# A change to a kernel

A Trainium2 kernel in raw Bass. Each change is traced through the code before it is run; then its result is given, and at the end why.

## The inputs

From the reference program:

~~~python
kernel_name = 'mk_macaron_d1_jaxref_r8_5e8370'
_drawn_inputs = setup_inputs
def setup_inputs(seed: int=0):
    np.random.seed(seed)
    _w = jnp.asarray
    def _L0_attn_setup():
        import jax, jax.numpy as jnp
        import numpy as np
        B, T, D, H = (4, 256, 128, 16)
        E = D // H
        DH = D // 4
        key = jax.random.key(seed)
        ks = jax.random.split(key, 9)
        s = D ** (-0.5)
        return {'x': jax.random.normal(ks[0], (B, T, D), jnp.float32), 'q_w': jax.random.normal(ks[1], (D, D), jnp.float32) * s, 'k_w': jax.random.normal(ks[2], (D, D), jnp.float32) * s, 'v_w': jax.random.normal(ks[3], (D, D), jnp.float32) * s, 'o_w': jax.random.normal(ks[4], (D, D), jnp.float32) * s, 'cs_w1': jax.random.normal(ks[5], (DH, D), jnp.float32) * s, 'cs_b1': jnp.zeros((DH,), jnp.float32), 'cs_w2': jax.random.normal(ks[6], (H, DH), jnp.float32) * DH ** (-0.5), 'cs_b2': jnp.zeros((H,), jnp.float32), 'decay_params': jax.random.normal(ks[7], (H, E), jnp.float32) + 3.0}
    _L0_attn_in = _L0_attn_setup()
    def _L0_ffn_setup():
        import jax, jax.numpy as jnp
        import numpy as np
        def _binarize(w):
            alpha = jax.lax.stop_gradient(jnp.mean(jnp.abs(w), axis=1, keepdims=True))
            bw = alpha * jnp.sign(w)
            return w + jax.lax.stop_gradient(bw - w)
        key = jax.random.key(seed)
        k1, k2, k3, k4, k5 = jax.random.split(key, 5)
        D, H = (128, 512)
        x = jax.random.normal(k1, (64, 196, D), dtype=jnp.float32)
        w1 = jax.random.normal(k2, (H, D), dtype=jnp.float32) * 0.02
        b1 = jax.random.normal(k3, (H,), dtype=jnp.float32) * 0.02
        w2 = jax.random.normal(k4, (D, H), dtype=jnp.float32) * 0.02
        b2 = jax.random.normal(k5, (D,), dtype=jnp.float32) * 0.02
        return {'x': x, 'w1': w1, 'b1': b1, 'w2': w2, 'b2': b2}
    _L0_ffn_in = _L0_ffn_setup()
    _d = {'L0_attn_x': _L0_attn_in['x'], 'L0_attn_q_w': _L0_attn_in['q_w'], 'L0_attn_k_w': _L0_attn_in['k_w'], 'L0_attn_v_w': _L0_attn_in['v_w'], 'L0_attn_o_w': _L0_attn_in['o_w'], 'L0_attn_cs_w1': _L0_attn_in['cs_w1'], 'L0_attn_cs_b1': _L0_attn_in['cs_b1'], 'L0_attn_cs_w2': _L0_attn_in['cs_w2'], 'L0_attn_cs_b2': _L0_attn_in['cs_b2'], 'L0_attn_decay_params': _L0_attn_in['decay_params'], 'L0_ffn_w1': _L0_ffn_in['w1'], 'L0_ffn_b1': _L0_ffn_in['b1'], 'L0_ffn_w2': _L0_ffn_in['w2'], 'L0_ffn_b2': _L0_ffn_in['b2']}
    _x0 = _d['L0_attn_x']
    _d['L0_attn_x'] = jax.random.normal(jax.random.fold_in(jax.random.key(seed), 1), (32, 256, 128), dtype=_x0.dtype)
    del _x0
    return _d
def setup_inputs(seed=0):
    import zlib
    import numpy as np
    out = dict(_drawn_inputs(seed))
    spreads = {'L0_attn_cs_b1': (0.0, 0.419), 'L0_attn_cs_b2': (0.0, 0.1)}
    factors = {'L0_ffn_b1': 8.0, 'L0_ffn_b2': 4.233}
    for name, (base, spread) in spreads.items():
        noise = np.random.default_rng([zlib.crc32(name.encode()), seed]).standard_normal(out[name].shape)
        drawn = base * np.exp(spread * noise) if base else spread * noise
        out[name] = jnp.asarray(drawn.astype(out[name].dtype))
    for name, factor in factors.items():
        out[name] = (out[name] * factor).astype(out[name].dtype)
    return out
~~~

## The kernel

This version passes the check below. Parts that the changes do not touch are left out, as marked.

~~~python
from contextlib import ExitStack
import concourse.bass as bass
from concourse import mybir
F32 = mybir.dt.float32
F32R = mybir.dt.float32r
ALU = mybir.AluOpType
ACT = mybir.ActivationFunctionType
AX_X = mybir.AxisListType.X
P = 128
BANK = 512
EPS = 1e-5
LAM_MAX = 0.9995
def macaron(nc, x, q_w, k_w, v_w, o_w, cs_w1, cs_b1, cs_w2, cs_b2, decay, w1, b1, w2, b2, out):
    SEQS, T, D = x.shape
    HEADS, E = decay.shape
    DH = cs_w1.shape[0]
    HID = w1.shape[0]
    TOKENS = SEQS * T
    BLK = 2 * BANK
    TILES = BLK // P
    NB = TOKENS // BLK
    NJ = HID // P
    assert D == P and HEADS * E == P and BLK % T == 0 and NB % 2 == 0 and NB >= 4 and NJ % 2 == 0 and E % 4 == 0
    LAG = 3
    DOWN_LAG = 3
    NP = 4
    WORK_FFN = (0, NB * (NJ + E))
    WORK_ATTN = NB * NJ
    TURN_ATTN = 2 * NB + 1
    TURN_FFN2 = TURN_ATTN + 5 + 7 * (NB - 1) + 2
    def turn_ffn(phase, n, what):
        if isinstance(n, int) and n == NB - 1 and what == "out":
            return (TURN_ATTN + 1, TURN_FFN2 + 2 * n)[phase]
        return (1, TURN_FFN2)[phase] + 2 * n + {"in": 0, "out": 1}[what]
    TURN_LAST = TURN_FFN2 + 2 * NB - 1
    def turn_first(what):
        return TURN_ATTN + {"q": -1, "k": 0, "v": 2, "c1": 3, "c2": 4}[what]
    def turn_attn(n, what, last=False):
        order = ["in", "out"] if last else ["in", "q", "k", "v", "out", "c1", "c2"]
        return TURN_ATTN + 5 + 7 * n + order.index(what)
    with ExitStack() as ctx:
        def sb(name, shape, dt=F32):
            return ctx.enter_context(nc.sbuf_tensor(name, shape, dt))
        def sem(name):
            return ctx.enter_context(nc.semaphore(name))
        turn = ctx.enter_context(nc.psum_tensor("turn", [P, BLK], F32))
        work = ctx.enter_context(nc.psum_tensor("work", [P, 2, BLK], F32))
        acc = ctx.enter_context(nc.psum_tensor("acc", [P, BLK], F32))
        x_res = sb("x_res", [P, NB * TILES, D])
        xn = sb("xn", [P, 2, TILES, D])
        bn = sb("bn", [P, 2, TILES, 6])
        neg_mean = sb("neg_mean", [P, 2, TILES])
        neg_mean_rstd = sb("neg_mean_rstd", [P, 2, TILES])
        diff = sb("diff", [P, 2, TILES])
        var_eps = sb("var_eps", [P, 2, TILES])
        rstd = sb("rstd", [P, 2, TILES])
# ... lines 57 to 104 left out
        x_load = [sem("x_load_0"), sem("x_load_1")]
# ... lines 106 to 109 left out
        consts = sem("consts")
        prep_dve = sem("prep_dve")
        prep_act = sem("prep_act")
        prep_pe = sem("prep_pe")
        bn_done = sem("bn_done")
        stats_done = sem("stats_done")
        moment_step = sem("moment_step")
        rstd_done = sem("rstd_done")
        shift_done = sem("shift_done")
        xn_done = sem("xn_done")
        turn_filled = sem("turn_filled")
        turn_drained = sem("turn_drained")
        xT_hi_done = sem("xT_hi_done")
        work_filled = sem("work_filled")
        work_drained = sem("work_drained")
        act_hi_done = sem("act_hi_done")
# ... lines 126 to 138 left out
        HALVES = [slice(0, BANK), slice(BANK, BLK)]
        def blocks(eng, body):
            body(0, 0, True, False)
            with eng.Fori(0, (NB - 4) // 2) as i:
                body(i * 2 + 1, 1, False, False)
                body(i * 2 + 2, 0, False, False)
            for n in range(NB - 3, NB):
                body(n, n % 2, False, n == NB - 1)
        block = ctx.enter_context(nc.Block())
        @block.sync
        def _(sp):
            for n in range(NB):
                if n >= 2:
                    sp.wait_ge(x_load[n % 2], 16 * (n // 2))
                sp.dma_start(x_res[:, n * TILES:(n + 1) * TILES, :],
                             x_dram[:, n * TILES:(n + 1) * TILES, :]).then_inc(x_load[n % 2], 16)
            for n in range(NB):
                sp.wait_ge(turn_drained, (turn_ffn(1, n + 1, "out") if n < NB - 1 else TURN_LAST) + 1)
                if n >= 2:
                    sp.wait_ge(x_store[n % 2], 16 * (n // 2))
                sp.dma_start(out_dram[:, n * TILES:(n + 1) * TILES, :],
                             x_res[:, n * TILES:(n + 1) * TILES, :]).then_inc(x_store[n % 2], 16)
            sp.wait_ge(x_store[0], 16 * (NB // 2))
            sp.wait_ge(x_store[1], 16 * (NB // 2))
        @block.gpsimd
        def _(pool):
            nc.gpsimd.memset(minus_half[:], -0.5).then_inc(consts, 1)
            nc.gpsimd.memset(ident[:], 0.0).then_inc(consts, 1)
            pool.wait_ge(consts, 2)
            nc.gpsimd.affine_select(out=ident[:], in_=ident[:], compare_op=ALU.not_equal, fill=1.0, base=0,
                                    pattern=[[-1, P]], channel_multiplier=1).then_inc(consts, 1)
            pool.wait_ge(consts, 3)
            def inverse_std(g, par, for_act=False):
                pool.wait_ge(stats_done, g + 1)
                nc.gpsimd.tensor_tensor(rstd[:, par, :], var_eps[:, par, :], minus_half[:],
                                        ALU.pow).then_inc(rstd_done, 1)
                if for_act:
                    pool.wait_ge(rstd_done, g + 1)
                    nc.gpsimd.tensor_tensor(neg_mean_rstd[:, par, :], neg_mean[:, par, :], rstd[:, par, :],
                                            ALU.mult).then_inc(shift_done, 1)
            inverse_std(0, 0)
            inverse_std(1, 1)
            def ffn(phase):
                def body(n, par, first, last):
                    for j in range(NJ - 1):
                        pool.wait_ge((act_hi_done, dve_hi_done)[j % 2], (phase * NB + n) * (NJ // 2) + j // 2 + 1)
                        nc.gpsimd.tensor_tensor(gelu_lo[:, j, :], gelu[:, j, :], gelu_hi[:, j, :].bitcast(F32),
                                                ALU.subtract).then_inc(pool_lo_done, 1)
                        if j == 1 and not (phase == 1 and isinstance(n, int) and n + 2 >= NB):
                            inverse_std(2 * phase * NB + n + 2, par)
                blocks(pool, body)
            def attn(n, par, first, last):
                for f in range(E):
                    if f == 4:
                        inverse_std(NB + n + 2, par, True)
                    s = n * E + f
                    pool.wait_ge(work_drained, WORK_ATTN + s + 1)
                    if f == 0:
                        pool.wait_ge(turn_drained, (turn_first("q") if first else turn_attn(n - 1, "q")) + 1)
                    if not (first and f < NP):
                        pool.wait_ge(qS_used, s - NP + 1)
                    nc.gpsimd.tensor_tensor(qS[:, f % NP, :], qT[:, par, :], state[:, f % NP, :],
                                            ALU.mult).then_inc(qS_done, 1)
            ffn(0)
            blocks(pool, attn)
            ffn(1)
        @block.scalar
        def _(act):
# ... lines 207 to 215 left out
            for m, (dst, src) in enumerate(loads):
                act.dma_start(dst, src).then_inc(w_ffn_load if m < N_FFN_LOADS else w_attn_load, 16)
            def prep_ffn():
                act.wait_ge(consts, 1)
# ... lines 220 to 233 left out
            def prep_attn():
                act.wait_ge(w_attn_load, 16 * (N_LOADS - N_FFN_LOADS))
                nc.scalar.activation(decay_tanh[:], decay_sb[:], ACT.Tanh, scale=0.5).then_inc(decay_tanh_done, 1)
                nc.scalar.mul(cs_b2_half[:], cs_b2_sb[:], 0.5).then_inc(prep_act, 1)
                act.wait_ge(prep_pe, 2)
                nc.scalar.copy(projT[:].rearrange("p a b -> p (a b)"), acc[:, 0:4 * P]).then_inc(prep_act, 1)
                nc.scalar.copy(v_wT[:].rearrange("p (f h) -> p f h", h=HEADS),
                               acc[:, 2 * P:3 * P].rearrange("p (h f) -> p f h", f=E)).then_inc(prep_act, 1)
                nc.scalar.copy(cs_w1T[:], acc[:, BANK:BANK + DH]).then_inc(prep_act, 1)
                nc.scalar.copy(cs_w2T[:], acc[0:DH, BANK + P:BANK + 2 * P]).then_inc(prep_act, 1)
            def prep_out():
                act.wait_ge(prep_pe, 3)
                nc.scalar.copy(o_wT[:].rearrange("p a b -> p (a b)"), acc[:]).then_inc(prep_act, 1)
                act.wait_ge(prep_dve, PREP_DVE)
            def split_hi(use, par):
                act.wait_ge(turn_filled, use + 1)
                nc.scalar.copy(xT_hi[:, par, :], turn[:]).then_inc(xT_hi_done, 1)
            def keep_xT(use):
                act.wait_ge(turn_filled, use + 1)
                nc.scalar.copy(xT[:], turn[:]).then_inc(turn_drained, 1)
            def result(par, read, count, scale, bias):
                act.wait_ge(read, count)
                if scale is None:
                    nc.scalar.copy(yT[:, par, :], acc[:]).then_inc(yT_done, 1)
                else:
                    nc.scalar.activation(yT[:, par, :], acc[:], ACT.Identity, bias=bias,
                                         scale=scale).then_inc(yT_done, 1)
            def ffn(phase):
                def body(n, par, first, last):
                    for j in range(NJ):
                        s = WORK_FFN[phase] + n * NJ + j
                        act.wait_ge(work_filled, s + 1)
                        if not (phase == 0 and first):
                            act.wait_ge(gelu_used, (phase * NB + n - 1) * NJ + j + 1)
                        nc.scalar.activation(gelu[:, j, :], work[:, j % 2, :], ACT.Gelu,
                                             bias=b1_sb[:, j:j + 1], scale=alpha1[:, j:j + 1]
                                             ).then_inc(work_drained, 1)
                        if phase == 0 and first and j == 0:
                            prep_out()
                        if j == 2 and not first:
                            result(1 - par, gelu_used, (phase * NB + n) * NJ, alpha2_half[:, 0:1], b2_half[:, 0:1])
                        if j % 2 == 0:
                            act.wait_ge(work_drained, s + 1)
                            nc.scalar.copy(gelu_hi[:, j, :], gelu[:, j, :]).then_inc(act_hi_done, 1)
                        if j == 1 and not (phase == 1 and last):
                            use = turn_ffn(phase, n, "in")
                            if last:
                                keep_xT(use)
                            else:
                                split_hi(use, 1 - par)
                        if phase == 0 and last and j >= 2:
                            project(("q", "k")[j - 2], turn_first(("q", "k")[j - 2]), 0, None)
                blocks(act, body)
                if phase == 0:
                    project("v", turn_first("v"), 0, None)
                    project("c1", turn_first("c1"), 0, None)
                result(1, gelu_used, (phase + 1) * NB * NJ, alpha2_half[:, 0:1], b2_half[:, 0:1])
                if phase == 0:
                    project("c2", turn_first("c2"), 0, None)
            def project(what, use, par, n):
                act.wait_ge(turn_filled, use + 1)
                if what == "q":
                    if n is not None and not (isinstance(n, int) and n == 0):
                        act.wait_ge(qS_done, n * E)
                    nc.scalar.copy(qT[:, par, :], turn[:]).then_inc(turn_drained, 1)
                elif what == "k":
                    if n is not None and not (isinstance(n, int) and n == 0):
                        act.wait_ge(kv_done, n * E)
                    nc.scalar.copy(kT[:, par, :], turn[:]).then_inc(turn_drained, 1)
                elif what == "v":
                    for a in (0, 1):
                        ins = nc.scalar.copy(v_parts[0:P // 2, par, a, :], turn[a * P // 2:(a + 1) * P // 2, :])
                    ins.then_inc(v_hi_done, 1)
                elif what == "c1":
                    if n is not None:
                        act.wait_ge(lam_step, 2 * n + 2)
                    nc.scalar.activation(c1, turn[0:DH, :], ACT.Tanh, bias=cs_b1_sb[:, 0:1]
                                         ).then_inc(turn_drained, 1)
                elif what == "c2":
                    nc.scalar.activation(c2[:], turn[:], ACT.Tanh, bias=cs_b2_half[:, 0:1], scale=0.5
                                         ).then_inc(turn_drained, 1)
                    act.wait_ge(turn_drained, use + 1)
                    nc.scalar.activation(c2[:], c2[:], ACT.Identity, bias=lam_base[:, 0:1],
                                         scale=lam_scale[:, 0:1]).then_inc(decay_done, 1)
            def normalise(g, n, par):
                for t in range(TILES):
                    m = n * TILES + t
                    src = x_res[:, m:m + 1, :] if isinstance(m, int) else x_res[:, bass.ds(m, 1), :]
                    ins = nc.scalar.activation(xn[:, par, t, :], src, ACT.Identity,
                                               bias=neg_mean_rstd[:, par, t:t + 1], scale=rstd[:, par, t:t + 1])
                ins.then_inc(xn_done, 1)
            def attn(n, par, first, last):
                for f in range(E):
                    if f == 0:
                        use = turn_attn(n, "in", last)
                        if last:
                            split_hi(use, 1 - par)
                        else:
                            keep_xT(use)
                    if f == 3 and not first:
                        result(1 - par, qS_used, n * E, None, None)
                    if f == 4:
                        act.wait_ge(shift_done, n + 1)
                        act.wait_ge(consts, 3)
                        normalise(NB + n + 2, n + 2 - (NB if isinstance(n, int) and n + 2 >= NB else 0), par)
                    if not last:
                        for at, what in ((1, "q"), (2, "k"), (3, "v"), (5, "c1"), (6, "c2")):
                            if f == at:
                                project(what, turn_attn(n, what), 1 - par, n)
            prep_ffn()
            split_hi(0, 0)
# ... lines 345 to 350 left out
        def _(dve):
            step = [0]
            def prep(ins, wait=True):
                ins.then_inc(prep_dve, 1)
                step[0] += 1
                if wait:
                    dve.wait_ge(prep_dve, step[0])
            def prep_signs():
                dve.wait_ge(w_ffn_load, 16 * N_FFN_LOADS)
                w12 = qS[:, 0, :]
                prep(nc.vector.tensor_scalar(neg12, w12, 0.0, None, ALU.is_lt))
                prep(nc.vector.scalar_tensor_tensor(sign12, w12, 0.0, neg12, ALU.is_gt, ALU.subtract))
            def prep_picks():
                dve.wait_ge(consts, 3)
                for f in range(E):
                    src = ident[:].rearrange("p (h e) -> p h e", e=E)[:, :, f:f + 1].broadcast_to([P, HEADS, E])
                    prep(nc.vector.tensor_copy(pick[:, f, :].rearrange("p (h e) -> p h e", e=E), src), False)
                for g in range(E // 2):
                    hi, lo = (ident[:, o + g * HEADS:o + (g + 1) * HEADS].rearrange("p (h a) -> p h a", a=1)
                              .broadcast_to([P, HEADS, E]) for o in (0, P // 2))
                    prep(nc.vector.tensor_tensor(pick_v[:, g, :].rearrange("p (h e) -> p h e", e=E), hi, lo,
                                                 ALU.add), False)
            def prep_rest():
                prep(nc.vector.tensor_scalar(b2_half[:], b2_sb[:], 0.5, None, ALU.mult), False)
                dve.wait_ge(decay_tanh_done, 1)
                prep(nc.vector.tensor_scalar(decay_tanh[:], decay_tanh[:], 0.5, 0.5, ALU.mult, ALU.add))
                prep(nc.vector.tensor_scalar(lam_scale[:], decay_tanh[:], 0.1, None, ALU.mult), False)
                prep(nc.vector.tensor_scalar(lam_base[:], decay_tanh[:], 1.1, None, ALU.mult), False)
                assert step[0] == PREP_DVE
            def tile_stats(g, n, par, first, count):
                for t in range(first, first + count):
                    ins = nc.vector.bn_stats(bn[:, par, t, :], x_res[:, tile(n, t), :])
                if first + count == TILES:
                    ins.then_inc(bn_done, 1)
            def moments_sum(g, n, par):
                mean_e, mean_o, m2_e, m2_o = (bn[:, par, :, k] for k in (1, 4, 2, 5))
                dve.wait_ge(bn_done, g + 1)
                nc.vector.tensor_tensor(neg_mean[:, par, :], mean_e, mean_o, ALU.add)
                nc.vector.tensor_tensor(diff[:, par, :], mean_e, mean_o, ALU.subtract)
                nc.vector.scalar_tensor_tensor(var_eps[:, par, :], m2_e, EPS * D, m2_o, ALU.add, ALU.add
                                               ).then_inc(moment_step, 1)
            def moments_mean(g, n, par):
                dve.wait_ge(moment_step, 2 * g + 1)
                nc.vector.tensor_scalar(neg_mean[:, par, :], neg_mean[:, par, :], -0.5, None, ALU.mult)
                nc.vector.scalar_tensor_tensor(diff[:, par, :], diff[:, par, :], 0.25, diff[:, par, :],
                                               ALU.mult, ALU.mult).then_inc(moment_step, 1)
            def moments_var(g, n, par):
                dve.wait_ge(moment_step, 2 * g + 2)
                nc.vector.scalar_tensor_tensor(var_eps[:, par, :], var_eps[:, par, :], 1.0 / D, diff[:, par, :],
                                               ALU.mult, ALU.add).then_inc(stats_done, 1)
            def statistics(g, n, par):
                tile_stats(g, n, par, 0, TILES)
                for part in (moments_sum, moments_mean, moments_var):
                    part(g, n, par)
            def normalise(g, n, par):
                dve.wait_ge(rstd_done, g + 1)
                for t in range(TILES):
                    ins = nc.vector.tensor_scalar(xn[:, par, t, :], x_res[:, tile(n, t), :],
                                                  neg_mean[:, par, t:t + 1], rstd[:, par, t:t + 1],
                                                  ALU.add, ALU.mult)
                ins.then_inc(xn_done, 1)
            def tile(n, t):
                return bass.ds(n * TILES + t, 1) if not isinstance(n, int) else slice(n * TILES + t, n * TILES + t + 1)
            def tiles(n):
                return bass.ds(n * TILES, TILES) if not isinstance(n, int) else slice(n * TILES, (n + 1) * TILES)
            def add_result(use, n):
                dve.wait_ge(turn_filled, use + 1)
                nc.vector.tensor_tensor(x_res[:, tiles(n), :], x_res[:, tiles(n), :],
                                        turn[:].rearrange("p (t d) -> p t d", d=D), ALU.add
                                        ).then_inc(turn_drained, 1)
            def split_lo(par, count, hi, lo, hi_done, uses=1):
                dve.wait_ge(hi_done, count)
                nc.vector.tensor_tensor(lo[:, par, :], turn[:], hi[:, par, :].bitcast(F32), ALU.subtract
                                        ).then_inc(turn_drained, uses)
            def split_v_lo(par, count):
                dve.wait_ge(v_hi_done, count)
                for a in (0, 1):
                    ins = nc.vector.tensor_tensor(v_parts[P // 2:P, par, a, :], turn[a * P // 2:(a + 1) * P // 2, :],
                                                  v_parts[0:P // 2, par, a, :].bitcast(F32), ALU.subtract)
                ins.then_inc(turn_drained, 1)
            def gelu_hi_part(phase, n, j):
                dve.wait_ge(work_drained, WORK_FFN[phase] + n * NJ + j + 1)
                nc.vector.tensor_copy(gelu_hi[:, j, :], gelu[:, j, :]).then_inc(dve_hi_done, 1)
            def gelu_lo_part(phase, n):
                j = NJ - 1
                dve.wait_ge(dve_hi_done, (phase * NB + n) * (NJ // 2) + j // 2 + 1)
                nc.vector.tensor_tensor(gelu_lo[:, j, :], gelu[:, j, :], gelu_hi[:, j, :].bitcast(F32), ALU.subtract
                                        ).then_inc(dve_lo_done, 1)
            def next_norm(phase, n, par, part):
                ahead = n + 2
                if isinstance(n, int) and ahead >= NB:
                    ahead -= NB
                    if phase == 2:
                        return
                part(phase * NB + n + 2, ahead, par)
            def ffn(phase):
                def body(n, par, first, last):
                    gelu_hi_part(phase, n, 1)
                    next_norm(2 * phase, n, par, lambda g, m, p: tile_stats(g, m, p, 0, TILES // 2))
                    if not last:
                        split_lo(1 - par, phase * NB + n + 2, xT_hi, xT_lo, xT_hi_done,
                                 2 if phase == 0 and first else 1)
                    next_norm(2 * phase, n, par, lambda g, m, p: tile_stats(g, m, p, TILES // 2, TILES // 2))
                    for part in (moments_sum, moments_mean, moments_var):
                        next_norm(2 * phase, n, par, part)
                    if not (phase == 0 and first):
                        add_result(turn_ffn(phase, n, "out"), NB - 1 if first else n - 1)
                    next_norm(2 * phase, n, par, normalise)
                    gelu_hi_part(phase, n, NJ - 1)
                    gelu_lo_part(phase, n)
                return body
            prep_picks()
            dve.wait_ge(x_load[0], 16)
            statistics(0, 0, 0)
            prep_signs()
            normalise(0, 0, 0)
            dve.wait_ge(x_load[1], 16)
            statistics(1, 1, 1)
            split_lo(0, 1, xT_hi, xT_lo, xT_hi_done)
            normalise(1, 1, 1)
            prep_rest()
            def ffn_first():
                dve.wait_ge(x_load[0], 16 * 2)
                ffn(0)(0, 0, True, False)
                with dve.Fori(0, (NB - 4) // 2) as i:
                    for half in (0, 1):
                        dve.wait_ge(x_load[1 - half], 16 * (i + 2 + half))
                        ffn(0)(i * 2 + 1 + half, 1 - half, False, False)
                for n in range(NB - 3, NB):
                    if n + 2 < NB:
                        dve.wait_ge(x_load[n % 2], 16 * ((n + 2) // 2 + 1))
                    ffn(0)(n, n % 2, False, n == NB - 1)
            def decay_of(par, count, m):
                dve.wait_ge(decay_done, m + 1)
                nc.vector.tensor_scalar(lam[:, par, :], c2[:], LAM_MAX, 0.0, ALU.min, ALU.max
                                        ).then_inc(lam_step, 1)
                dve.wait_ge(lam_step, count + 1)
                nc.vector.memset(lam[:, par, :].rearrange("p (s t) -> p s t", t=T)[:, :, 0:1], 0.0
                                 ).then_inc(lam_step, 1)
            def attn(n, par, first, last):
                for f in range(E):
                    s = WORK_ATTN + n * E + f
                    dve.wait_ge(work_filled, s + 1)
                    nc.vector.tensor_tensor(work[:, f % 2, :], work[:, f % 2, :], kT[:, par, :], ALU.mult
                                            ).then_inc(kv_done, 1)
                    if f < 2:
                        next_norm(1, n, par, lambda g, m, p: tile_stats(g, m, p, f * TILES // 2, TILES // 2))
                    elif f == 2:
                        next_norm(1, n, par, moments_sum)
                        next_norm(1, n, par, moments_mean)
                    elif f == 3:
                        next_norm(1, n, par, moments_var)
                    if f == 0 and not first:
                        decay_of(par, n * 2, n)
                    if not (first and f < NP):
                        dve.wait_ge(qS_done, n * E + f - NP + 1)
                    if f == 0:
                        dve.wait_ge(lam_step, n * 2 + 2)
                    dve.wait_ge(kv_done, n * E + f + 1)
                    nc.vector.tensor_tensor_scan(state[:, f % NP, :], lam[:, par, :], work[:, f % 2, :], 0.0,
                                                 ALU.mult, ALU.add).then_inc(work_drained, 1)
                    if f == 0 and last:
                        split_lo(1 - par, NB + 1, xT_hi, xT_lo, xT_hi_done)
                    if f == 3 and not last:
                        split_v_lo(1 - par, n + 2)
                    if f == 4:
                        add_result(turn_attn(n, "out", last), NB - 1 if first else n - 1)
            ffn_first()
            split_v_lo(0, 1)
            decay_of(0, 0, 0)
            blocks(dve, attn)
            blocks(dve, ffn(1))
            add_result(TURN_LAST, NB - 1)
        @block.tensor
        def _(pe):
            def turn_tiles(dst, src_of, ins_of=None):
                for t in range(TILES):
                    ins = nc.tensor.transpose(dst[:, t * P:(t + 1) * P], src_of(t), ident[:])
                return ins
            def prep_ffn():
                pe.wait_ge(consts, 3)
                pe.wait_ge(prep_dve, SIGNS)
                for j in range(NJ + HID // P):
                    nc.tensor.transpose(work[:, 0, j * P:(j + 1) * P], sign12[:, j * P:(j + 1) * P], ident[:])
                nc.tensor.transpose(work[:, 1, 0:NJ], b1_rows[:], ident[0:NJ, 0:NJ]).then_inc(prep_pe, 1)
            def prep_attn():
                pe.wait_ge(w_attn_load, 16 * (N_LOADS - N_FFN_LOADS))
                for j in range(4):
                    nc.tensor.transpose(acc[:, j * P:(j + 1) * P], proj_sb[:, j, :], ident[:])
                nc.tensor.transpose(acc[:, BANK:BANK + DH], cs_w1_sb[:], ident[0:DH, 0:DH])
                nc.tensor.transpose(acc[0:DH, BANK + P:BANK + 2 * P], cs_w2_sb[:], ident[:]).then_inc(prep_pe, 1)
            def prep_out():
                pe.wait_ge(prep_act, PREP_ACT - 1)
                pe.wait_ge(prep_dve, PICKS)
                for f in range(E):
                    ins = nc.tensor.matmul(acc[:, f * P:(f + 1) * P], pick[:, f, :], projT[:, 3, :],
                                           start=True, stop=True)
                ins.then_inc(prep_pe, 1)
            def turn_in(use, g, par, uses=1):
                pe.wait_ge(xn_done, g + 1)
                if not (isinstance(use, int) and use == 0):
                    pe.wait_ge(turn_drained, use)
                turn_tiles(turn, lambda t: xn[:, par, t, :]).then_inc(turn_filled, uses)
            def turn_out(use, g, par):
                pe.wait_ge(yT_done, g + 1)
                pe.wait_ge(turn_drained, use)
                turn_tiles(turn, lambda t: yT[:, par, t * P:(t + 1) * P]).then_inc(turn_filled, 1)
            def hidden(phase, n, j, par, first):
                s = WORK_FFN[phase] + n * NJ + j
                if not (phase == 0 and first and j < 2):
                    pe.wait_ge(work_drained, s - 1)
                for half in HALVES:
                    w = sign1T[:, j * P:(j + 1) * P]
                    nc.tensor.matmul(work[:, j % 2, half], w, xT_hi[:, par, half], start=True, stop=False)
                    ins = nc.tensor.matmul(work[:, j % 2, half], w, xT_lo[:, par, half], start=False, stop=True)
                ins.then_inc(work_filled, 1)
            def down(phase, n, j, first):
                if j < NJ - 1:
                    pe.wait_ge(pool_lo_done, (phase * NB + n) * (NJ - 1) + j + 1)
                else:
                    pe.wait_ge(dve_lo_done, phase * NB + n + 1)
                if j == 0 and not (phase == 0 and first):
                    pe.wait_ge(yT_done, 2 * phase * NB + n)
                for half in HALVES:
                    w = sign2T[:, j * D:(j + 1) * D]
                    nc.tensor.matmul(acc[:, half], w, gelu_hi[:, j, half], start=(j == 0), stop=False)
                    ins = nc.tensor.matmul(acc[:, half], w, gelu_lo[:, j, half], start=False, stop=(j == NJ - 1))
                ins.then_inc(gelu_used, 1)
            def ffn(phase):
                def body(n, par, first, last):
                    for j in range(NJ):
                        if j == 0:
                            use = (turn_ffn(phase, n - 1, "in") if not first
                                   else 0 if phase == 0 else turn_attn(NB - 1, "in", True))
                            pe.wait_ge(turn_drained, use + 1)
                        hidden(phase, n, j, par, first)
                        if phase == 0 and first and j == 0:
                            prep_out()
                        if phase == 0 and first and j == DOWN_LAG:
                            pe.wait_ge(prep_act, PREP_ACT)
                        if j == 1 and not (phase == 1 and last):
                            turn_in(turn_ffn(phase, n, "in"), 2 * phase * NB + n + 1, 1 - par,
                                    2 if phase == 0 and first else 1)
                        if phase == 0 and last and j >= 2:
                            project(("q", "k")[j - 2], turn_first(("q", "k")[j - 2]))
                        if j >= DOWN_LAG:
                            down(phase, n, j - DOWN_LAG, first)
                        elif not first:
                            down(phase, n - 1, j - DOWN_LAG + NJ, False)
                        if j == NJ - 1 and not (phase == 0 and first):
                            turn_out(turn_ffn(phase, n, "out"), 2 * phase * NB + n - 1, 1 - par)
                blocks(pe, body)
                for m, j in enumerate(range(NJ - DOWN_LAG, NJ)):
                    down(phase, NB - 1, j, False)
                    if phase == 0:
                        project(("v", "c1", "c2")[m], turn_first(("v", "c1", "c2")[m]))
            def project(what, use):
                pe.wait_ge(turn_drained, use)
                w, src, rows = {"q": (projT[:, 0, :], xT, P), "k": (projT[:, 1, :], xT, P),
                                "v": (v_wT[:], xT, P), "c1": (cs_w1T[:], xT, DH),
                                "c2": (cs_w2T[:], c1, P)}[what]
                for half in HALVES:
                    ins = nc.tensor.matmul(turn[0:rows, half], w, src[:, half], start=True, stop=True)
                ins.then_inc(turn_filled, 1)
            def spread_v(n, f, par):
                pe.wait_ge(work_drained, WORK_ATTN + n * E + f - 1)
                for half in HALVES:
                    ins = nc.tensor.matmul(work[:, f % 2, half], pick_v[:, f % (E // 2), :],
                                           v_parts[:, par, f // (E // 2), half], start=True, stop=True)
                ins.then_inc(work_filled, 1)
            def out_proj(n, f):
                pe.wait_ge(qS_done, n * E + f + 1)
                if f == 0:
                    pe.wait_ge(yT_done, NB + n)
                for half in HALVES:
                    ins = nc.tensor.matmul(acc[:, half], o_wT[:, f, :], qS[:, f % NP, half],
                                           start=(f == 0), stop=(f == E - 1))
                ins.then_inc(qS_used, 1)
            def attn(n, par, first, last):
                for f in range(E):
                    if f == 0:
                        pe.wait_ge(turn_drained, (turn_first("v") if first else turn_attn(n - 1, "v")) + 1)
                    spread_v(n, f, par)
                    if f == 0:
                        turn_in(turn_attn(n, "in", last), NB + n + 1, 1 - par)
                    if not last and 1 <= f <= 3:
                        what = ("q", "k", "v")[f - 1]
                        project(what, turn_attn(n, what))
                    if f >= LAG:
                        out_proj(n, f - LAG)
                    elif not first:
                        out_proj(n - 1, f - LAG + E)
                    if f == 4:
                        turn_out(turn_attn(n, "out", last), NB + n - 1, 1 - par)
                    if not last and 5 <= f <= 6:
                        what = ("c1", "c2")[f - 5]
                        project(what, turn_attn(n, what))
            prep_ffn()
            turn_in(0, 0, 0)
            prep_attn()
            pe.wait_ge(prep_act, PREP_FFN)
            ffn(0)
            blocks(pe, attn)
# ... lines 654 to 657 left out
N_LOADS, N_FFN_LOADS = 13, 4
PICKS = 8
SIGNS = PICKS + 4 + 2
PREP_DVE = SIGNS + 4
PREP_FFN = 1 + 4 + 1 + 2 + 3
PREP_ACT = PREP_FFN + 1 + 5
_INS = ["L0_attn_x", "L0_attn_q_w", "L0_attn_k_w", "L0_attn_v_w", "L0_attn_o_w", "L0_attn_cs_w1", "L0_attn_cs_b1",
        "L0_attn_cs_w2", "L0_attn_cs_b2", "L0_attn_decay_params", "L0_ffn_w1", "L0_ffn_b1", "L0_ffn_w2", "L0_ffn_b2"]
def kernel(**inputs):
# ... lines 667 to 672 left out
    for name in _INS:
        a = _np.ascontiguousarray(inputs[name])
        arrays[f"in_{name}"] = a
        args.append(nc.dram_tensor(f"in_{name}", a.shape, _mybir.dt.from_np(a.dtype), kind="ExternalInput").ap())
    shape = arrays["in_L0_attn_x"].shape
    args.append(nc.dram_tensor("out_0", shape, _mybir.dt.float32, kind="ExternalOutput").ap())
# ... lines 679 to 682 left out
~~~

## The check

Each version is built for the chip and then run in the instruction-level simulator with its race detector on. The run must end, and the outputs must be finite and agree with the reference within bounds. A version can fail by a data race, a semaphore race, a deadlock, NaN or inf, wrong values, a read of memory that it has not written, or a refusal by the build. The simulator fills memory that was never written with NaN and refuses most reads of bytes that still belong to an earlier tile.

## Change 1, to the kernel above

~~~diff
--- before.py
+++ after.py
@@ -23,6 +23,7 @@
     assert D == P and HEADS * E == P and BLK % T == 0 and NB % 2 == 0 and NB >= 4 and NJ % 2 == 0 and E % 4 == 0
     LAG = 3
     DOWN_LAG = 3
+    ACT_TILES = 3
     NP = 4
     WORK_FFN = (0, NB * (NJ + E))
     WORK_ATTN = NB * NJ
@@ -116,7 +117,8 @@
         moment_step = sem("moment_step")
         rstd_done = sem("rstd_done")
         shift_done = sem("shift_done")
-        xn_done = sem("xn_done")
+        xn_dve_done = sem("xn_dve_done")
+        xn_act_done = sem("xn_act_done")
         turn_filled = sem("turn_filled")
         turn_drained = sem("turn_drained")
         xT_hi_done = sem("xT_hi_done")
@@ -144,6 +146,17 @@
                 body(i * 2 + 2, 0, False, False)
             for n in range(NB - 3, NB):
                 body(n, n % 2, False, n == NB - 1)
+        def blocks_landed(eng, body):
+            eng.wait_ge(x_load[0], 16 * 2)
+            body(0, 0, True, False)
+            with eng.Fori(0, (NB - 4) // 2) as i:
+                for half in (0, 1):
+                    eng.wait_ge(x_load[1 - half], 16 * (i + 2 + half))
+                    body(i * 2 + 1 + half, 1 - half, False, False)
+            for n in range(NB - 3, NB):
+                if n + 2 < NB:
+                    eng.wait_ge(x_load[n % 2], 16 * ((n + 2) // 2 + 1))
+                body(n, n % 2, False, n == NB - 1)
         block = ctx.enter_context(nc.Block())
         @block.sync
         def _(sp):
@@ -168,14 +181,15 @@
             nc.gpsimd.affine_select(out=ident[:], in_=ident[:], compare_op=ALU.not_equal, fill=1.0, base=0,
                                     pattern=[[-1, P]], channel_multiplier=1).then_inc(consts, 1)
             pool.wait_ge(consts, 3)
-            def inverse_std(g, par, for_act=False):
+            def inverse_std(g, par):
+                if not (isinstance(g, int) and g < 4):
+                    pool.wait_ge(xn_act_done, g - 3)
                 pool.wait_ge(stats_done, g + 1)
                 nc.gpsimd.tensor_tensor(rstd[:, par, :], var_eps[:, par, :], minus_half[:],
                                         ALU.pow).then_inc(rstd_done, 1)
-                if for_act:
-                    pool.wait_ge(rstd_done, g + 1)
-                    nc.gpsimd.tensor_tensor(neg_mean_rstd[:, par, :], neg_mean[:, par, :], rstd[:, par, :],
-                                            ALU.mult).then_inc(shift_done, 1)
+                pool.wait_ge(rstd_done, g + 1)
+                nc.gpsimd.tensor_tensor(neg_mean_rstd[:, par, :], neg_mean[:, par, :], rstd[:, par, :],
+                                        ALU.mult).then_inc(shift_done, 1)
             inverse_std(0, 0)
             inverse_std(1, 1)
             def ffn(phase):
@@ -190,7 +204,7 @@
             def attn(n, par, first, last):
                 for f in range(E):
                     if f == 4:
-                        inverse_std(NB + n + 2, par, True)
+                        inverse_std(NB + n + 2, par)
                     s = n * E + f
                     pool.wait_ge(work_drained, WORK_ATTN + s + 1)
                     if f == 0:
@@ -258,6 +272,20 @@
                 else:
                     nc.scalar.activation(yT[:, par, :], acc[:], ACT.Identity, bias=bias,
                                          scale=scale).then_inc(yT_done, 1)
+            def normalise(phase, n, par, count):
+                ahead = n + 2
+                if isinstance(n, int) and ahead >= NB:
+                    ahead -= NB
+                    if phase == 2:
+                        return
+                act.wait_ge(shift_done, phase * NB + n + 1)
+                act.wait_ge(consts, 3)
+                for t in range(TILES - count, TILES):
+                    m = ahead * TILES + t
+                    src = x_res[:, m:m + 1, :] if isinstance(m, int) else x_res[:, bass.ds(m, 1), :]
+                    ins = nc.scalar.activation(xn[:, par, t, :], src, ACT.Identity,
+                                               bias=neg_mean_rstd[:, par, t:t + 1], scale=rstd[:, par, t:t + 1])
+                ins.then_inc(xn_act_done, 1)
             def ffn(phase):
                 def body(n, par, first, last):
                     for j in range(NJ):
@@ -283,7 +311,12 @@
                                 split_hi(use, 1 - par)
                         if phase == 0 and last and j >= 2:
                             project(("q", "k")[j - 2], turn_first(("q", "k")[j - 2]), 0, None)
-                blocks(act, body)
+                        if j == NJ - 1:
+                            normalise(2 * phase, n, par, ACT_TILES)
+                if phase == 0:
+                    blocks_landed(act, body)
+                else:
+                    blocks(act, body)
                 if phase == 0:
                     project("v", turn_first("v"), 0, None)
                     project("c1", turn_first("c1"), 0, None)
@@ -315,13 +348,6 @@
                     act.wait_ge(turn_drained, use + 1)
                     nc.scalar.activation(c2[:], c2[:], ACT.Identity, bias=lam_base[:, 0:1],
                                          scale=lam_scale[:, 0:1]).then_inc(decay_done, 1)
-            def normalise(g, n, par):
-                for t in range(TILES):
-                    m = n * TILES + t
-                    src = x_res[:, m:m + 1, :] if isinstance(m, int) else x_res[:, bass.ds(m, 1), :]
-                    ins = nc.scalar.activation(xn[:, par, t, :], src, ACT.Identity,
-                                               bias=neg_mean_rstd[:, par, t:t + 1], scale=rstd[:, par, t:t + 1])
-                ins.then_inc(xn_done, 1)
             def attn(n, par, first, last):
                 for f in range(E):
                     if f == 0:
@@ -333,9 +359,7 @@
                     if f == 3 and not first:
                         result(1 - par, qS_used, n * E, None, None)
                     if f == 4:
-                        act.wait_ge(shift_done, n + 1)
-                        act.wait_ge(consts, 3)
-                        normalise(NB + n + 2, n + 2 - (NB if isinstance(n, int) and n + 2 >= NB else 0), par)
+                        normalise(1, n, par, TILES)
                     if not last:
                         for at, what in ((1, "q"), (2, "k"), (3, "v"), (5, "c1"), (6, "c2")):
                             if f == at:
@@ -402,13 +426,13 @@
                 tile_stats(g, n, par, 0, TILES)
                 for part in (moments_sum, moments_mean, moments_var):
                     part(g, n, par)
-            def normalise(g, n, par):
+            def normalise(g, n, par, count=TILES - ACT_TILES):
                 dve.wait_ge(rstd_done, g + 1)
-                for t in range(TILES):
+                for t in range(count):
                     ins = nc.vector.tensor_scalar(xn[:, par, t, :], x_res[:, tile(n, t), :],
                                                   neg_mean[:, par, t:t + 1], rstd[:, par, t:t + 1],
                                                   ALU.add, ALU.mult)
-                ins.then_inc(xn_done, 1)
+                ins.then_inc(xn_dve_done, 1)
             def tile(n, t):
                 return bass.ds(n * TILES + t, 1) if not isinstance(n, int) else slice(n * TILES + t, n * TILES + t + 1)
             def tiles(n):
@@ -446,13 +470,10 @@
             def ffn(phase):
                 def body(n, par, first, last):
                     gelu_hi_part(phase, n, 1)
-                    next_norm(2 * phase, n, par, lambda g, m, p: tile_stats(g, m, p, 0, TILES // 2))
+                    next_norm(2 * phase, n, par, statistics)
                     if not last:
                         split_lo(1 - par, phase * NB + n + 2, xT_hi, xT_lo, xT_hi_done,
                                  2 if phase == 0 and first else 1)
-                    next_norm(2 * phase, n, par, lambda g, m, p: tile_stats(g, m, p, TILES // 2, TILES // 2))
-                    for part in (moments_sum, moments_mean, moments_var):
-                        next_norm(2 * phase, n, par, part)
                     if not (phase == 0 and first):
                         add_result(turn_ffn(phase, n, "out"), NB - 1 if first else n - 1)
                     next_norm(2 * phase, n, par, normalise)
@@ -463,23 +484,12 @@
             dve.wait_ge(x_load[0], 16)
             statistics(0, 0, 0)
             prep_signs()
-            normalise(0, 0, 0)
+            normalise(0, 0, 0, TILES)
             dve.wait_ge(x_load[1], 16)
             statistics(1, 1, 1)
             split_lo(0, 1, xT_hi, xT_lo, xT_hi_done)
-            normalise(1, 1, 1)
+            normalise(1, 1, 1, TILES)
             prep_rest()
-            def ffn_first():
-                dve.wait_ge(x_load[0], 16 * 2)
-                ffn(0)(0, 0, True, False)
-                with dve.Fori(0, (NB - 4) // 2) as i:
-                    for half in (0, 1):
-                        dve.wait_ge(x_load[1 - half], 16 * (i + 2 + half))
-                        ffn(0)(i * 2 + 1 + half, 1 - half, False, False)
-                for n in range(NB - 3, NB):
-                    if n + 2 < NB:
-                        dve.wait_ge(x_load[n % 2], 16 * ((n + 2) // 2 + 1))
-                    ffn(0)(n, n % 2, False, n == NB - 1)
             def decay_of(par, count, m):
                 dve.wait_ge(decay_done, m + 1)
                 nc.vector.tensor_scalar(lam[:, par, :], c2[:], LAM_MAX, 0.0, ALU.min, ALU.max
@@ -515,7 +525,7 @@
                         split_v_lo(1 - par, n + 2)
                     if f == 4:
                         add_result(turn_attn(n, "out", last), NB - 1 if first else n - 1)
-            ffn_first()
+            blocks_landed(dve, ffn(0))
             split_v_lo(0, 1)
             decay_of(0, 0, 0)
             blocks(dve, attn)
@@ -546,8 +556,13 @@
                     ins = nc.tensor.matmul(acc[:, f * P:(f + 1) * P], pick[:, f, :], projT[:, 3, :],
                                            start=True, stop=True)
                 ins.then_inc(prep_pe, 1)
-            def turn_in(use, g, par, uses=1):
-                pe.wait_ge(xn_done, g + 1)
+            def turn_in(use, g, par, uses=1, shared=True, shared_from=0):
+                if isinstance(g, int) and g < 2:
+                    pe.wait_ge(xn_dve_done, g + 1)
+                else:
+                    pe.wait_ge(xn_act_done, g - 1)
+                    if shared:
+                        pe.wait_ge(xn_dve_done, g + 1 - shared_from)
                 if not (isinstance(use, int) and use == 0):
                     pe.wait_ge(turn_drained, use)
                 turn_tiles(turn, lambda t: xn[:, par, t, :]).then_inc(turn_filled, uses)
@@ -590,7 +605,8 @@
                             pe.wait_ge(prep_act, PREP_ACT)
                         if j == 1 and not (phase == 1 and last):
                             turn_in(turn_ffn(phase, n, "in"), 2 * phase * NB + n + 1, 1 - par,
-                                    2 if phase == 0 and first else 1)
+                                    2 if phase == 0 and first else 1,
+                                    shared=not (phase == 1 and first), shared_from=phase * NB)
                         if phase == 0 and last and j >= 2:
                             project(("q", "k")[j - 2], turn_first(("q", "k")[j - 2]))
                         if j >= DOWN_LAG:
@@ -632,7 +648,7 @@
                         pe.wait_ge(turn_drained, (turn_first("v") if first else turn_attn(n - 1, "v")) + 1)
                     spread_v(n, f, par)
                     if f == 0:
-                        turn_in(turn_attn(n, "in", last), NB + n + 1, 1 - par)
+                        turn_in(turn_attn(n, "in", last), NB + n + 1, 1 - par, shared=first)
                     if not last and 1 <= f <= 3:
                         what = ("q", "k", "v")[f - 1]
                         project(what, turn_attn(n, what))
~~~

### Trace

1. Hunks in order.
- `ACT_TILES = 3`: a constant.
- `xn_done` becomes `xn_dve_done` and `xn_act_done`.
- `blocks_landed`: a block loop with `x_load` waits, for any engine.
- Pool `inverse_std`: loses `for_act`, gains a wait on `xn_act_done`, and always writes `neg_mean_rstd` and increments `shift_done`.
- Pool `attn`: the call loses its `True`.
- Scalar `normalise(phase, n, par, count)`: reads `x_res`, `rstd`, `neg_mean_rstd`; writes `xn` tiles from 8-count to 7. It is called at the end of each FFN block and at f == 4 of attention.
- Scalar ffn(0) runs under `blocks_landed`.
- Vector `normalise`: 5 tiles by default, 8 for g = 0 and 1; `statistics` runs in one piece.
- Vector `ffn_first` is replaced by `blocks_landed`.
- Tensor `turn_in`: waits on the two new semaphores.

2. Numbers: TOKENS = 8192, BLK = 1024, TILES = 8, NB = 8, NJ = 4, E = 8. Normalisations are g = 0 to 23: g = 0, 1 in the preamble, 2..9 in ffn(0), 10..17 in attention, 18..23 in ffn(1) for n = 0..5.

3. Do the tile ranges cover `xn`? Vector writes t = 0..4 and ScalarE `range(TILES - count, TILES)` = 5..7, so all eight are written once. In attention count = 8 gives 0..7 on ScalarE alone. g = 0 and 1 are all Vector. Coverage is complete, and the operands are of kinds already used in the kernel (SBUF fp32 with [P,1] scalars).

4. Are the `turn_in` counts right? ScalarE increments `xn_act_done` once per g from 2, so g finishes at g-1, and `pe.wait_ge(xn_act_done, g - 1)` is exact. Vector reaches 10 at g = 9, then 11 at g = 18, which is g-7. For ffn(1) the wait is g+1-8 = g-7, exact. Attention n = 0 takes g = 9, shared, 10, exact. Attention n = 1..7 take g = 10..16, ScalarE only, `shared=first` false. ffn(1) first takes g = 17, also ScalarE only. All of these match.

5. Does the new Pool wait protect the old statistics or lock up? For g it asks `xn_act_done >= g - 3`, which is g-2 finished. At g = 4 (Pool block 2) that is 1, given by ScalarE at the end of block 0. At g = 10 it is 7, given by g = 8 in ffn(0) block 6. Inside Fori at g = 3 the target is 0, met at once. Every target lies in an earlier block, so no cycle appears here, and the WAR on `rstd` and `neg_mean_rstd` against the g-2 readers holds.

6. Is `neg_mean` still safe, now that Pool reads it in FFN? Within one FFN phase Vector rewrites that parity in block n+2 after `gelu_hi_part(phase, n, 1)`, which waits for ScalarE's gelu of block n+2. ScalarE is past its normalise of g by then. Whether being past that normalise alone proves Pool's read of `neg_mean` finished depends on the `shift_done` count, taken next.

7. How high does `shift_done` stand after the product for g? The old code incremented it only for `for_act`, i.e. g = 10, 11, ..., so attention block n needed n+1. Now `inverse_std(0, 0)` and `inverse_std(1, 1)` increment it as well, so g = 0 gives 1, g = 1 gives 2, g = 2 gives 3: after g it stands at g+1. ScalarE waits with
`act.wait_ge(shift_done, phase * NB + n + 1)`, while g = phase*NB + n + 2. The needed value is phase*NB + n + 3. The wait is two low:
- ffn(0), n = 0, g = 2: waits 1, needs 3.
- ffn(0), n = 3, g = 5: waits 4, needs 6.
- attention n = 0, g = 10: waits 9, needs 11.
- ffn(1), n = 5, g = 23: waits 22, needs 24.
Each wait only proves that g-2, the former contents of the same parity slot, was written.

8. Does another edge order Pool's write for g = 2 before ScalarE's read in block 0? ScalarE in block 0 waits on: `work_filled` for j = 0..3; `prep_dve` at PREP_DVE in `prep_out`; `turn_filled` in `split_hi`; its own `work_drained`; then `x_load[0]` (before the block), `shift_done >= 1` and `consts >= 3`. The `gelu_used` waits are skipped for `phase == 0 and first`.
- `work_filled` at 4 comes from `hidden(0, 0, 3, ...)`, which waits on `work_drained` of j = 1. PE reaches it before `down(0, 0, 0)`, so before its first `pool_lo_done` wait. PE at j = 1 waited for `xn_dve_done >= 2`, which precedes Vector's statistics for g = 2.
- `prep_dve` comes from `prep_rest`, also before those statistics.
- Pool writes `rstd[:, 0, :]` and `neg_mean_rstd[:, 0, :]` for g = 2 after gelu_lo of j = 1 and after `stats_done >= 3`. Nothing that Pool signals from then on reaches ScalarE before its read.
No path exists. ScalarE also has no wait on `rstd_done`, so the `rstd` read is equally unordered.

9. Is the reverse order enforced instead, which would make it stale rather than racing? Pool for g = 2 skips the `xn_act_done` wait (`g < 4`). For g >= 4 it waits for g-2 only, not for the read of g. Neither order is imposed, so write and read of the same SBUF bytes are concurrent.

10. Does a steady block help? In block n, ScalarE at j = 3 waits `gelu_used >= n*4`, i.e. down of block n-1, which rests on Pool and Vector work of block n-1. Pool's `inverse_std(n + 2)` is in block n. The gap is the same there.

11. Remaining places. `blocks_landed` on ScalarE: `x_load[0] >= 32` before block 0 covers x block 2; in Fori, i = 0, half = 0 waits `x_load[1] >= 32` for block 3; n = 5 waits `x_load[1] >= 64` for block 7. SP issues each next load of a parity only after the previous count is full, so the counts are unambiguous. `xn[:, par]` reuse: ScalarE writes g = n+2 after its `split_hi` of the turn holding g = n, so PE has read the slot.

12. Weighing: coverage, the split semaphores, loads and deadlock all close. The one fault is `shift_done`, whose count now starts at g = 0 while ScalarE's target counts from g = 2. It is met first in ffn(0) block 0, where ScalarE's activations read `rstd` and `neg_mean_rstd` unordered with Pool's writes for g = 2. The values could also come out stale, but the race detector should report the unordered pair before any comparison of outputs. The left-out lines of `prep_ffn` precede all of this. The forecast is a data race.

Verdict before the run: it fails with a data race (chance of passing: 3 in 100).

### Result

The version failed with a data race.

~~~text
RaceCondition: Single-core race (core 0)
WRITE(rstd) without proper synchronization with prior op READ(rstd) which is Activation instruction #40, but this WRITE is only synchronized with Activation instructions through #35.
Prior Instruction I-619 : ACT Activation wait:S[consts]>=3 out=[dt.float32@xn_set+640:[[2048, 128], [1, 128]]] in=[dt.float32@x_res_set+2688:[[8192, 128], [1, 128]], dt.float32@neg_mean_rstd_set+5:[[16, 128], [1, 1]], dt.float32@rstd_set+5:[[16, 128], [1, 1]], 0] func=ActivationFunctionType.Identity 
Current Instruction I-112 :  PL TensorTensor wait:S[stats_done]>=3 out=[dt.float32@rstd_set:[[16, 128], [1, 8]]] in=[dt.float32@var_eps_set:[[16, 128], [1, 8]], dt.float32@minus_half_set:[[8, 128], [1, 8]]] op=AluOpType.pow  update:S[rstd_done]++1
~~~

## Trying a fix

Step 7 found this fault. Activation #40, I-619, reads `rstd_set+5` and tile 21 of `x_res` for g = 2; Pool's I-112, waiting `stats_done>=3`, writes that `rstd`. Activation is ordered only through #35. `shift_done` must reach g + 1, so `n + 1` becomes `n + 3`.

~~~diff
--- before.py
+++ after.py
@@ -279,5 +279,5 @@
                     if phase == 2:
                         return
-                act.wait_ge(shift_done, phase * NB + n + 1)
+                act.wait_ge(shift_done, phase * NB + n + 3)
                 act.wait_ge(consts, 3)
                 for t in range(TILES - count, TILES):
~~~

The wait now names the product of the same g, which follows Pool's `rstd` write, and covers FFN and attention alike. The last target, 24 at g = 23, equals the total number of increments. Pool's product for g needs ScalarE only through earlier normalisations and gelu steps already issued, so no cycle forms. It also orders Pool's `neg_mean` read before Vector's next rewrite. A hidden second race is the remaining risk, and a small one. Chance of passing: 92 in 100.

The patched version passed the check.

The patched version passed in the simulator with its race detector on; it was not run on a chip. The patch cures the fault: it makes ScalarE wait for the products that its activations read. ScalarE keeps three tiles of each FFN normalisation, so nothing of the change is given up. The printed code shows no second wait on `shift_done` to mend. The try's sentence on what Pool's product needs from ScalarE is too narrow: in attention, PE issues `spread_v` at f == 3 after `project` at f == 2, which waits on `turn_drained`, so before the last block the product also rests on ScalarE's `keep_xT` and its copy for "q" in that block. Both come before f == 4 in ScalarE's own order, so there is still no cycle. Hunks that no run tested alone are not proven.

## Why change 1 failed

On a semaphore that rises by 1 at a time and is never cleared or lowered, a counting wait proves none of the increments past its target, and the target counts from the first increment on. Before the change, `shift_done` counted attention's products alone, so `n + 1` named the current one, and Vector's FFN normalise waited for `rstd_done` at g + 1. The Trainium skill's architecture page ("The Big Picture") calls unsynced concurrent access to one memory by independent engines a real hazard, so on a chip tiles could be scaled with an earlier block's statistics (not run).

The trace in hindsight. The forecast was right and its cause is the real one. Step 7 decided it, and its four pairs of counts recount correctly. Steps 8 and 9 then showed that neither direction is ordered. Step 8's list of waits omits `act.wait_ge(prep_pe, 3)` in `prep_out`. That wait changes nothing, since PE's own `prep_out` in block 0 waits only on `prep_act` and on `prep_dve` at PICKS, neither of which depends on Pool's work for g = 2. Step 6 left the read of `neg_mean` open until the `shift_done` count was known; with the target raised, its argument closes for the products that ScalarE waits for and whose parity Vector rewrites in the same FFN phase. In the patched version the split counts of step 4, the `g - 3` wait of step 5 and the load waits of step 11 stand unchanged, and it passes in the simulator.

To carry over. When a semaphore that was incremented only in one phase is now incremented from the first item on, recount every wait on it from the new origin, and check that the target stands for the current item and not for the slot's former contents.
